# A change to a kernel

A Trainium2 kernel in raw Bass. Each change is traced through the code before it is run; then its result is given, and at the end why.

## The inputs

From the reference program:

~~~python
kernel_name = 'mk_decoder_postln_d1_seqx_r8_5469e0'
~~~

The reference program's inputs, by name, type and shape:

~~~text
x: float32 [16, 64, 512]
ctx_4096: float32 [16, 64, 512]
L0_attn_Wq: float32 [512, 512]
L0_attn_Wk: float32 [512, 128]
L0_attn_Wv: float32 [512, 128]
L0_attn_Wo: float32 [512, 512]
L0_xattn_Wq: float32 [512, 64]
L0_xattn_Wkv: float32 [1024, 64]
L0_xattn_Wout: float32 [64, 512]
L0_xattn_b_out: float32 [64]
L0_xattn_g: float32 [1, 64, 1]
L0_ffn_gate_w: float32 [16, 512]
L0_ffn_bias: float32 [16]
L0_ffn_Wg: float32 [16, 256, 512]
L0_ffn_Wu: float32 [16, 256, 512]
L0_ffn_Wd: float32 [16, 512, 256]
L0_ffn_Sg: float32 [256, 512]
L0_ffn_Su: float32 [256, 512]
L0_ffn_Sd: float32 [512, 256]
~~~

## The kernel

This version passes the check below. Parts that the changes do not touch are left out, as marked.

~~~python
from contextlib import ExitStack
import concourse.bass as bass
import concourse.mybir as mybir
import numpy as np
F32, F16, BF16, U32 = mybir.dt.float32, mybir.dt.float16, mybir.dt.bfloat16, mybir.dt.uint32
ALU = mybir.AluOpType
ACT = mybir.ActivationFunctionType
AX = mybir.AxisListType
B, S, H = 16, 64, 512
PAIRS = B // 2
HC = H // 128
NHQ, NHKV, D = 32, 8, 16
# ... lines 13 to 15 left out
E, TOPK, I = 16, 4, 256
EPS = 1e-5
WS = 64.0
NEG = -1e30
BLOCKS = B * S * TOPK // 256 + E
# ... lines 21 to 26 left out
def decoder_layer(nc, d):
    ctx = ExitStack()
    with ctx:
        def sb(name, shape, dt=F32):
            return ctx.enter_context(nc.sbuf_tensor(name, shape, dt))
# ... lines 32 to 34 left out
        def sem(name):
            return ctx.enter_context(nc.semaphore(name))
        ident = sb("ident", [128, 128])
        eps = sb("eps", [128, 1])
        gbias = sb("gbias", [128, E])
        xres = sb("xres", [128, PAIRS, H])
# ... lines 41 to 44 left out
        before = sb("before", [128, E, E])
# ... lines 46 to 127 left out
        py = px[:].rearrange("p (i c) -> p i c", i=2)
        pzt = pf[:, 0:256]
        s_const, s_wraw, s_wqkv, s_wh, s_wl = (sem(n) for n in ("s_const", "s_wraw", "s_wqkv", "s_wh", "s_wl"))
        s_setv, s_setp, s_seta = sem("s_setv"), sem("s_setp"), sem("s_seta")
        s_ld_xt, s_ld_x, s_ld_c, s_ld_ct = (sem(n) for n in ("s_ld_xt", "s_ld_x", "s_ld_c", "s_ld_ct"))
        s_xh, s_xl, s_qkv, s_rope, s_vbd = (sem(n) for n in ("s_xh", "s_xl", "s_qkv", "s_rope", "s_vbd"))
        s_qkt, s_qts, s_kbd, s_sc = (sem(n) for n in ("s_qkt", "s_qts", "s_kbd", "s_sc"))
        s_amax, s_asub, s_aexp, s_asum, s_arec = (sem(n) for n in ("s_amax", "s_asub", "s_aexp", "s_asum", "s_arec"))
        s_anorm, s_pt, s_pts, s_pv, s_ot, s_wo = (sem(n) for n in ("s_anorm", "s_pt", "s_pts", "s_pv", "s_ot", "s_wo"))
        s_ln1, s_rs1 = sem("s_ln1"), sem("s_rs1")
        s_ch, s_cl, s_x1h, s_x1l = (sem(n) for n in ("s_ch", "s_cl", "s_x1h", "s_x1l"))
        s_kmm, s_kmax, s_kneg, s_kexp, s_ktr, s_kts = (sem(n) for n in ("s_kmm", "s_kmax", "s_kneg", "s_kexp", "s_ktr", "s_kts"))
        s_kx, s_kxs, s_m, s_krec, s_mts = (sem(n) for n in ("s_kx", "s_kxs", "s_m", "s_krec", "s_mts"))
        s_qmm, s_qmax, s_qsub, s_qexp, s_qsum, s_qrec = (sem(n) for n in ("s_qmm", "s_qmax", "s_qsub", "s_qexp", "s_qsum", "s_qrec"))
        s_qnorm, s_qtr, s_xq = (sem(n) for n in ("s_qnorm", "s_qtr", "s_xq"))
        s_fin, s_oc, s_osq, s_var, s_vln, s_rst = (sem(n) for n in ("s_fin", "s_oc", "s_osq", "s_var", "s_vln", "s_rst"))
        s_ln2, s_rs2, s_x2st, s_x2t, s_xfh, s_xfl, s_gate, s_score = (
            sem(n) for n in ("s_ln2", "s_rs2", "s_x2st", "s_x2t", "s_xfh", "s_xfl", "s_gate", "s_score"))
        s_y2 = sem("s_y2")
        s_zero, s_ldsh, s_x2w = sem("s_zero"), sem("s_ldsh"), sem("s_x2w")
        s_out = [sem(f"s_out{i}") for i in range(4)]
        s_route, s_gu, s_sg, s_z, s_zt, s_zh, s_zl, s_y, s_acc = (
            sem(n) for n in ("s_route", "s_gu", "s_sg", "s_z", "s_zt", "s_zh", "s_zl", "s_y", "s_acc"))
        s_stat3, s_rs3, s_norm3 = sem("s_stat3"), sem("s_rs3"), sem("s_norm3")
# ... lines 152 to 173 left out
        with nc.Block() as block:
            @block.sync
            def _(sp):
                def load_xt(j):
                    if due(j):
                        sp.wait_ge(s_xl, j)
                    sp.dma_start(xt_st[:], d["xt"][bass.ds(j, 1)].rearrange("o p c t -> (o p) c t")).then_inc(s_ld_xt, 16)
                def load_x(j):
                    if due(4 * j - 3):
                        sp.wait_ge(s_ln1, 4 * j - 3)
                    sp.dma_start(x_st[:], d["x"][bass.ds(j, 1)].rearrange("o p h -> (o p) h")).then_inc(s_ld_x, 16)
                def load_c(j):
                    if due(2 * j):
                        sp.wait_ge(s_cl, 2 * j)
                    sp.dma_start(ctx_st[:], d["ctx"][bass.ds(j, 1)].rearrange("o p h -> (o p) h")).then_inc(s_ld_c, 16)
                def load_ct(j):
                    if due(j):
                        sp.wait_ge(s_kx, j)
                    sp.dma_start(ctxt_st[:], d["ctxt"][bass.ds(j, 1)].rearrange("o p c t -> (o p) c t")).then_inc(s_ld_ct, 16)
# ... lines 193 to 199 left out
                def store_x2(j):
# ... lines 201 to 203 left out
                    sp.dma_start(x2_rows[bass.ds(128 * j, 128)], xres[:, bass.ds(j, 1), :].rearrange("p o h -> p (o h)")).then_inc(s_x2w, 16)
# ... lines 205 to 229 left out
            def _(pe):
# ... lines 231 to 382 left out
                def gate(j):
# ... lines 384 to 386 left out
                    for i, (x, w) in enumerate(parts):
                        for c in range(HC):
                            mm = pe.matmul(pf[:, 0:E], x[:, bass.ds(j, 1), c, :].rearrange("p o t -> p (o t)"), w[:, c, :],
# ... lines 390 to 438 left out
            def _(act):
# ... lines 440 to 444 left out
                def values(j):
# ... lines 446 to 448 left out
                    for b in range(2):
                        for g in range(2):
                            act.activation(vbd[64 * g:64 * g + 64, b, :, g, :],
                                           pa[64 * b:64 * b + 64, 640:768].rearrange("p (a g d) -> p a g d", a=4, g=2)[:, :, g, :],
                                           ACT.Copy, scale=1 / WS).then_inc(s_vbd, 1)
# ... lines 454 to 459 left out
                def a_exp(j, b):
                    act.wait_ge(s_asub, 2 * j + b + 1)
                    act.activation(prob[:, b], prob[:, b], ACT.Exp, scale=D ** -0.5).then_inc(s_aexp, 1)
# ... lines 463 to 477 left out
                def root1(j):
                    act.wait_ge(s_ln1, 4 * j + 3)
                    act.activation(ln1[:], mv1[:, 1:2], ACT.Ln, bias=eps[:]).then_inc(s_rs1, 1)
                    act.wait_ge(s_rs1, 2 * j + 1)
                    act.activation(rstd1[:], ln1[:], ACT.Exp, scale=-0.5).then_inc(s_rs1, 1)
# ... lines 483 to 487 left out
                def split_x1(j, b):
# ... lines 489 to 491 left out
                    act.activation(xs[64 * b:64 * b + 64, b, :],
                                   xres[64 * b:64 * b + 64, bass.ds(j, 1), :].rearrange("p o h -> p (o h)"),
                                   ACT.Copy).then_inc(s_x1h, 1)
                def k_exp(j, u):
# ... lines 496 to 502 left out
                    act.activation(k_e[:, u % 2, :], pk[:, 0:512], ACT.Exp, bias=kmx[:, u:u + 1], scale=-1.0,
# ... lines 504 to 517 left out
                def q_exp(j, u):
                    act.wait_ge(s_qsub, 8 * j + u + 1)
                    act.activation(q_e[:, u % 2, :], q_e[:, u % 2, :], ACT.Exp, scale=1 / WS).then_inc(s_qexp, 1)
# ... lines 521 to 528 left out
                def centre(j):
# ... lines 530 to 532 left out
                    act.activation(oc[:], pf[:], ACT.Identity, bias=bc[:]).then_inc(s_oc, 1)
                    act.wait_ge(s_oc, j + 1)
                    act.activation(osq[:], oc[:], ACT.Square).then_inc(s_osq, 1)
                def root_o(j):
                    act.wait_ge(s_var, j + 1)
                    act.activation(ort[:], pf[:], ACT.Ln, bias=eps[:]).then_inc(s_vln, 1)
                    act.wait_ge(s_vln, j + 1)
                    act.activation(ort[:], ort[:], ACT.Exp, scale=-0.5).then_inc(s_rst, 1)
                def root2(j):
                    act.wait_ge(s_ln2, 4 * j + 3)
                    act.activation(ln2[:], mv2[:, 1:2], ACT.Ln, bias=eps[:]).then_inc(s_rs2, 1)
                    act.wait_ge(s_rs2, 2 * j + 1)
                    act.activation(rstd2[:], ln2[:], ACT.Exp, scale=-0.5).then_inc(s_rs2, 1)
                def x2t_hi(j):
                    act.wait_ge(s_x2t, j + 1)
                    act.activation(xf_h[:, bass.ds(j, 1)].rearrange("p o c t -> p (o c t)"), pf[:], ACT.Copy).then_inc(s_xfh, 1)
                def score_out(j):
                    act.wait_ge(s_gate, j + 1)
                    act.activation(score[:, bass.ds(j, 1), :].rearrange("p o e -> p (o e)"), pf[:, 0:E], ACT.Copy,
                                   scale=-1 / WS).then_inc(s_score, 1)
                def setup():
                    act.wait_ge(s_wraw, 16 * len(RAW))
                    act.activation(xwq_h[:], xw_in[:, 0, :], ACT.Copy, scale=WS).then_inc(s_seta, 1)
                    act.activation(xwk_h[:], xw_in[:, 1, :], ACT.Copy, scale=-1.0).then_inc(s_seta, 1)
                    act.activation(gw_h[:], gw_in[:], ACT.Copy, scale=WS).then_inc(s_seta, 1)
# ... lines 558 to 626 left out
                for c in range(0, HC, 2):
                    act.activation(wqkv_h[:, c:c + 2, :], w_in[:, c:c + 2, :], ACT.Copy, scale=WS).then_inc(s_wh, 1)
                walk(act, attention, iteration)
            @block.vector
            def _(dve):
                def rotate(j):
# ... lines 633 to 637 left out
                    dve.tensor_tensor(qk_cos[:].rearrange("p a b c -> p a (b c)"), qk.rearrange("p a b c -> p a (b c)"),
                                      rope[:, 0, :].unsqueeze(1).to_broadcast([128, n, 16]), ALU.mult).then_inc(s_rope, 1)
                    for half in range(2):
                        dve.tensor_tensor(qk_sin[:, :, half, :], qk[:, :, 1 - half, :],
                                          rope[:, 1, 8 * half:8 * half + 8].unsqueeze(1).to_broadcast([128, n, 8]),
                                          ALU.mult).then_inc(s_rope, 1)
                    dve.wait_ge(s_rope, 4 * j + 3)
                    dve.tensor_tensor(qk_cos[:], qk_cos[:], qk_sin[:], ALU.add).then_inc(s_rope, 1)
                def key_blocks(j):
# ... lines 647 to 649 left out
                    dve.tensor_tensor(kbd[:],
                                      pa[:, 768:896].rearrange("p (b m) -> p b m", b=2).unsqueeze(2).to_broadcast([128, 2, NHKV, S]),
                                      kmask[:].unsqueeze(1).unsqueeze(3).to_broadcast([128, 2, NHKV, S]), ALU.mult).then_inc(s_kbd, 1)
                def a_softmax(j, b):
# ... lines 654 to 659 left out
                    dve.tensor_tensor(prob[:, b], sc, amax[:, b, :].unsqueeze(2).to_broadcast([128, 16, S]),
                                      ALU.subtract).then_inc(s_asub, 1)
                def a_total(j, b):
                    dve.wait_ge(s_aexp, 2 * j + b + 1)
                    dve.tensor_reduce(asum[:, b, :], prob[:, b], AX.X, ALU.add).then_inc(s_asum, 1)
# ... lines 665 to 668 left out
                def norm1_stats(j):
                    dve.wait_ge(s_wo, j + 1)
                    dve.wait_ge(s_ld_x, 16 * (j + 1))
                    dve.tensor_tensor(y1[:], pa[:, 512:1024], x_st[:], ALU.add).then_inc(s_ln1, 1)
                    dve.wait_ge(s_ln1, 4 * j + 1)
                    dve.bn_stats(st1[:], y1[:]).then_inc(s_ln1, 1)
                    dve.wait_ge(s_ln1, 4 * j + 2)
                    dve.memset(pause[:], 0.0)
                    dve.bn_aggr(mv1[:], st1[:]).then_inc(s_ln1, 1)
                def norm1(j):
                    dve.wait_ge(s_rs1, 2 * j + 2)
                    dve.tensor_scalar(xres[:, bass.ds(j, 1), :].rearrange("p o h -> p (o h)"), y1[:], mv1[:, 0:1], rstd1[:],
                                      ALU.subtract, ALU.mult).then_inc(s_ln1, 1)
# ... lines 682 to 686 left out
                def q_max(j, u):
# ... lines 688 to 693 left out
                    dve.tensor_tensor(q_e[:, u % 2, :].rearrange("p (h d) -> p h d", d=XD), q,
                                      qmx[:, u, :].unsqueeze(2).to_broadcast([128, XH, XD]), ALU.subtract).then_inc(s_qsub, 1)
                def q_total(j, u):
                    dve.wait_ge(s_qexp, 8 * j + u + 1)
                    dve.tensor_reduce(qsum[:, u, :], q_e[:, u % 2, :].rearrange("p (h d) -> p h d", d=XD), AX.X,
                                      ALU.add).then_inc(s_qsum, 1)
# ... lines 700 to 708 left out
                def m_out(j):
# ... lines 710 to 713 left out
                    dve.scalar_tensor_tensor(m_t[:].rearrange("p t b o -> p (t b) o"),
                                             pf[:].rearrange("p (g o) -> p g o", o=XD), XD ** -0.5,
                                             krec[:].rearrange("p t b -> p (t b)").unsqueeze(2).to_broadcast([128, 8, XD]),
                                             ALU.mult, ALU.mult).then_inc(s_mts, 1)
                def norm2_stats(j):
                    dve.wait_ge(s_rst, j + 1)
                    dve.scalar_tensor_tensor(y2[:], oc[:], xvec[:, 1:2], ort[:], ALU.mult, ALU.mult).then_inc(s_ln2, 1)
                    dve.wait_ge(s_ln2, 4 * j + 1)
                    dve.tensor_tensor(y2[:], y2[:], xres[:, bass.ds(j, 1), :].rearrange("p o h -> p (o h)"),
                                      ALU.add).then_inc(s_y2, 1)
                    dve.wait_ge(s_y2, j + 1)
                    dve.bn_stats(st2[:], y2[:]).then_inc(s_ln2, 1)
                    dve.wait_ge(s_ln2, 4 * j + 2)
                    dve.memset(pause[:], 0.0)
                    dve.bn_aggr(mv2[:], st2[:]).then_inc(s_ln2, 1)
                def norm2(j):
# ... lines 730 to 732 left out
                    dve.tensor_scalar(x2_st[:], y2[:], mv2[:, 0:1], rstd2[:], ALU.subtract, ALU.mult).then_inc(s_ln2, 1)
                def x2t_lo(j):
                    dve.wait_ge(s_xfh, j + 1)
                    dve.tensor_tensor(xf_l[:, bass.ds(j, 1)].rearrange("p o c t -> p (o c t)"), pf[:],
                                      xf_h[:, bass.ds(j, 1)].rearrange("p o c t -> p (o c t)"), ALU.subtract).then_inc(s_xfl, 1)
                def setup():
# ... lines 739 to 742 left out
                    dve.tensor_reduce(bmean[:], xvec[:, 2:2 + XD], AX.X, ALU.add).then_inc(s_setv, 1)
                    dve.wait_ge(s_seta, SETA)
                    for raw, hi, lo in ((xw_in[:, 0, :], xwq_h[:], xwq_l[:]), (gw_in[:], gw_h[:], gw_l[:])):
                        dve.scalar_tensor_tensor(lo, raw, WS, hi, ALU.mult, ALU.subtract).then_inc(s_setv, 1)
                    dve.scalar_tensor_tensor(xwk_l[:], xw_in[:, 1, :], -1.0, xwk_h[:], ALU.mult, ALU.subtract).then_inc(s_setv, 1)
                def setup_values():
                    dve.wait_ge(s_setp, 1)
                    dve.tensor_reduce(pmean[:], pf[:].rearrange("p (h o) -> p h o", o=XD), AX.X, ALU.add).then_inc(s_setv, 1)
                    dve.scalar_tensor_tensor(bc[:], bmean[:], -1 / XD, xvec[:, 0:1], ALU.mult, ALU.add).then_inc(s_setv, 1)
                    dve.wait_ge(s_setv, 11)
                    dve.tensor_scalar(pmean[:], pmean[:], 1 / XD, None, ALU.mult).then_inc(s_setv, 1)
                    dve.wait_ge(s_setv, 13)
                    for b in range(2):
                        rows = slice(64 * b, 64 * b + 64)
                        dve.tensor_tensor(pbd[rows, :, b, :], pf[rows, :].rearrange("p (h o) -> p h o", o=XD),
                                          pmean[rows, :].unsqueeze(2).to_broadcast([64, XH, XD]), ALU.subtract).then_inc(s_setv, 1)
# ... lines 759 to 810 left out
                dve.memset(eps[:], EPS).then_inc(s_setv, 1)
                for c in range(0, HC, 2):
                    dve.wait_ge(s_wh, c // 2 + 1)
                    dve.scalar_tensor_tensor(wqkv_l[:, c:c + 2, :], w_in[:, c:c + 2, :], WS, wqkv_h[:, c:c + 2, :],
                                             ALU.mult, ALU.subtract).then_inc(s_wl, 1)
                walk(dve, attention, iteration)
            @block.gpsimd
            def _(pool):
                def a_norm(j, b):
                    pool.wait_ge(s_arec, 2 * j + b + 1)
                    pool.tensor_tensor(prob[:, b], prob[:, b], arec[:, b, :].unsqueeze(2).to_broadcast([128, 16, S]),
                                       ALU.mult).then_inc(s_anorm, 1)
                def q_norm(j, u):
                    pool.wait_ge(s_qrec, 8 * j + u + 1)
                    q = q_e[:, u % 2, :].rearrange("p (h d) -> p h d", d=XD)
                    pool.tensor_tensor(q, q, qrec[:, u, :].unsqueeze(2).to_broadcast([128, XH, XD]),
                                       ALU.mult).then_inc(s_qnorm, 1)
                def keep_x2(j):
                    pool.wait_ge(s_ln2, 4 * j + 4)
                    pool.wait_ge(s_x2t, j + 1)
                    pool.tensor_copy(xres[:, bass.ds(j, 1), :].rearrange("p o h -> p (o h)"), x2_st[:]).then_inc(s_x2st, 1)
                def split_x(j):
# ... lines 833 to 836 left out
                    pool.tensor_tensor(xt_l[:], xt_st[:], xt_h[:], ALU.subtract).then_inc(s_xl, 1)
                def split_c(j, b):
# ... lines 839 to 841 left out
                    pool.tensor_tensor(cs[64 - 64 * b:128 - 64 * b, b, :], ctx_st[64 * b:64 * b + 64, :],
                                       cs[64 * b:64 * b + 64, b, :], ALU.subtract).then_inc(s_cl, 1)
                def split_x1(j, b):
# ... lines 845 to 847 left out
                    pool.tensor_tensor(xs[64 - 64 * b:128 - 64 * b, b, :],
                                       xres[64 * b:64 * b + 64, bass.ds(j, 1), :].rearrange("p o h -> p (o h)"),
                                       xs[64 * b:64 * b + 64, b, :], ALU.subtract).then_inc(s_x1l, 1)
# ... lines 851 to 905 left out
        st3 = sb("st3", [128, PAIRS, 6])
        mv3 = sb("mv3", [128, PAIRS, 2])
        ln3 = sb("ln3", [128, PAIRS, 1])
        rstd3 = sb("rstd3", [128, PAIRS, 1])
        y3 = sb("y3", [128, 4, H])
        SLOT, GUC = WEXP // 6, 4 * I * HC // 2
        gu_raw = sb("gu_raw", [128, 2, GUC])
        dn_raw = sb("dn_raw", [128, 2, WEXP - GUC])
        sh_h = sb("sh_h", [128, WEXP], F16)
        sh_l = sb("sh_l", [128, WEXP], F16)
        tri = sb("tri", [128, 128], F16)
        count = sb("count", [128, 128])
        token = sb("token", [128, PAIRS])
        ones = sb("ones", [128, 128], F16)
        sel = sb("sel", [128, PAIRS, E], F16)
        mask = sb("mask", [128, PAIRS, TOPK, E])
        top = sb("top", [128, PAIRS, 8])
        top_e = sb("top_e", [128, PAIRS, 8], U32)
        top_f = sb("top_f", [128, PAIRS, 8])
        count_h = sb("count_h", [128, 128], F16)
        pick = sb("pick", [128, PAIRS, TOPK, E])
        blocks = sb("blocks", [128, E])
        begin = sb("begin", [128, E])
        end = sb("end", [128, E])
        by_pair = sb("by_pair", [128, E])
        pairs_f = sb("pairs_f", [128, 1])
        pairs_i = sb("pairs_i", [128, 1], mybir.dt.int32)
        wk = sb("wk", [128, PAIRS, TOPK])
        posk = sb("posk", [128, PAIRS, TOPK])
        basek = sb("basek", [128, PAIRS, TOPK])
        tile_in = sb("tile_in", [128, PAIRS, TOPK])
        lane = sb("lane", [128, PAIRS, TOPK])
# ... lines 938 to 943 stand in the diff
        row_i = sb("row_i", [128, BLOCKS], U32)
        ids = sb("ids", [128, TILES], U32)
        at_w = sb("at_w", [128, 4], U32)
        at_x = sb("at_x", [128, 4], U32)
        xg = sb("xg", [128, 4, H])
        xg_h = sb("xg_h", [128, 2, HC, 128], F16)
        xg_l = sb("xg_l", [128, 2, HC, 128], F16)
        ysb = sb("ysb", [128, 2, H])
        yg = sb("yg", [128, 8, H])
        s_tab, s_sco, s_shh, s_shl, s_pos, s_ids = (
            sem(n) for n in ("s_tab", "s_sco", "s_shh", "s_shl", "s_pos", "s_ids"))
        h_gu, h_sg, h_z, h_zt, h_zh, h_zl, h_y = (sem(n) for n in ("h_gu", "h_sg", "h_z", "h_zt", "h_zh", "h_zl", "h_y"))
# ... lines 956 to 966 stand in the diff
        def pairs_of_blocks(eng):
            return eng.value_load(pairs_i[0:1, 0:1], min_val=0, max_val=BLOCKS // 4) + BLOCKS // 4
        with nc.Block() as block:
            @block.sync
            def _(sp):
                for name, tile in (("tri", tri), ("count", count), ("token", token)):
                    sp.dma_start(tile[:], d[name]).then_inc(s_tab, 16)
                sp.wait_ge(s_route, PAIRS_STEP)
                n = pairs_of_blocks(sp)
                with sp.Fori(0, n) as p:
                    for q in range(4):
                        sp.wait_ge(s_yo, 4 * p + q + 1)
                        sp.dma_start(y_rows[bass.ds(512 * p + 128 * q, 128)], ysb[:, q % 2]).then_inc(s_sty[q % 2], 16)
                for i in range(PAIRS):
                    sp.wait_ge(s_norm3, i + 1)
                    sp.dma_start(d["out"][i], y3[:, i % 4]).then_inc(s_out[i % 4], 16)
                for sent in s_out:
                    sp.wait_ge(sent, 16 * (PAIRS // 4))
            @block.tensor
            def _(pe):
                def shared(tiles):
                    first, behind = tiles[0], tiles[-1] + 1
                    for i in range(first, behind + 2):
                        if i < behind:
                            if i >= 2:
                                pe.wait_ge(h_z, i - 1)
                            for n, (x, w) in enumerate(((xf_h, sh_h), (xf_h, sh_l), (xf_l, sh_h))):
                                for c in range(HC):
                                    mm = pe.matmul(pgu[:, i % 2, :], x[:, i, c, :], w[:, 512 * c:512 * c + 512],
                                                   start=(n == 0 and c == 0), stop=(n == 2 and c == HC - 1))
                            mm.then_inc(h_gu, 1)
                        if first < i <= behind:
                            pe.wait_ge(h_z, i)
                            if i >= 2:
                                pe.wait_ge(h_zl, i - 1)
                            for c in range(2):
                                mm = pe.transpose(pzt[:, 128 * c:128 * c + 128], z[:, (i - 1) % 2, 128 * c:128 * c + 128], ident[:])
                            mm.then_inc(h_zt, 1)
                        if i >= first + 2:
                            pe.wait_ge(h_zl, i - 1)
                            if i >= 4:
                                pe.wait_ge(s_acc, i - 3)
                            for n, (x, w) in enumerate(((z_h, sh_h), (z_h, sh_l), (z_l, sh_h))):
                                for c in range(2):
                                    mm = pe.matmul(py[:, i % 2, :], x[:, i % 2, c, :], w[:, 2048 + 512 * c:2560 + 512 * c],
                                                   start=(n == 0 and c == 0), stop=(n == 2 and c == 1))
                            mm.then_inc(h_y, 1)
# ... lines 1014 to 1023 left out
                shared(EARLY)
                for k in range(PAIRS * TOPK):
                    if k % (PAIRS * TOPK // 2) == 0:
                        pe.wait_ge(s_put, 2 + k // (PAIRS * TOPK // 2))
                    if k % TOPK == 0:
                        pe.wait_ge(s_put_act, k // TOPK + 1)
                    mm = pe.matmul(pa[:, 1024:1024 + TILES], at_lane[:, k, :], at_tile[:, k, :],
                                   start=(k == 0), stop=(k == PAIRS * TOPK - 1))
# ... lines 1032 to 1083 left out
                pe.wait_ge(s_acc, len(EARLY))
# ... lines 1085 to 1100 left out
                shared(LATE)
            @block.scalar
            def _(act):
                act.wait_ge(s_route, 2)
                act.activation(score[:], score[:], ACT.Exp).then_inc(s_sco, 1)
                act.wait_ge(s_ldsh, 16)
                for lo, hi in SHARED:
                    act.activation(sh_h[:, lo:hi], sh_raw[:, lo:hi], ACT.Copy, scale=WS).then_inc(s_shh, 1)
                def shared(tiles):
                    first, behind = tiles[0], tiles[-1] + 1
                    for i in range(first, behind + 1):
                        if i < behind:
                            act.wait_ge(h_gu, i + 1)
                            if i >= 2:
                                act.wait_ge(h_z, i - 1)
                            act.activation(sg[:, i % 2, :], pgu[:, i % 2, 0:I], ACT.Silu, scale=1 / WS).then_inc(h_sg, 1)
                        if i > first:
                            act.wait_ge(h_zt, i)
                            if i >= 3:
                                act.wait_ge(h_y, i - 2)
                            act.activation(z_h[:, (i - 1) % 2].rearrange("p c t -> p (c t)"), pzt[:], ACT.Copy).then_inc(h_zh, 1)
                shared(EARLY)
                act.wait_ge(s_put, 1)
                for i in range(PAIRS):
                    part = at_tile[:, TOPK * i:TOPK * i + TOPK].rearrange("p k t -> p (k t)")
                    act.activation(part, part, ACT.Copy, scale=token[:, i:i + 1]).then_inc(s_put_act, 1)
                def split_gu(s, piece):
                    lo, hi = PIECES[piece]
                    act.activation(w_h[:, s, lo:hi], gu_raw[:, s, lo:hi], ACT.Copy, scale=WS).then_inc(s_guh, 1)
                def split_dn(s):
                    act.activation(w_h[:, s, GUC:WEXP], dn_raw[:, s], ACT.Copy, scale=WS).then_inc(s_dnh, 1)
# ... lines 1132 to 1135 left out
                def out(q):
                    act.activation(ysb[:, (q + 1) % 2], py[:, (q + 1) % 2, :], ACT.Copy, scale=1 / (WS * ZS)).then_inc(s_yo, 1)
                def pair(p, first, last):
                    for q in range(4):
# ... lines 1140 to 1173 left out
                        act.activation(sg[:, q % 2, :], pgu[:, q % 2, 0:I], ACT.Silu, scale=1 / WS).then_inc(s_sg, 1)
# ... lines 1175 to 1177 left out
                                act.wait_ge(s_y, 4 * p + q - 2)
                            turned(q)
                act.wait_ge(s_route, PAIRS_STEP)
                n = pairs_of_blocks(act)
                act.wait_ge(h_z, len(EARLY))
                act.wait_ge(h_y, len(EARLY))
                act.wait_ge(s_xt, 1)
                split_x(0)
                act.wait_ge(s_ldgu[0], 16)
                split_gu(0, 0)
                split_gu(0, 1)
                pair(0, True, False)
                with act.Fori(1, n - 1) as p:
                    pair(p, False, False)
                pair(n - 1, False, True)
                act.wait_ge(s_zt, 4 * n)
                act.wait_ge(s_y, 4 * n - 2)
                turned(0)
                act.wait_ge(s_sty[1], 32 * n - 32)
                out(0)
                act.wait_ge(s_y, 4 * n - 1)
                act.wait_ge(s_sty[0], 32 * n - 16)
                out(1)
                act.wait_ge(s_y, 4 * n)
                act.wait_ge(s_sty[1], 32 * n - 16)
# ... lines 1203 to 1213 stand in the diff
                def step(ins):
                    nonlocal steps
                    ins.then_inc(s_route, 1)
                    steps += 1
                    dve.wait_ge(s_route, steps)
                choices = [128, PAIRS, TOPK, E]
                def route(part):
                    if part == 0:
                        step(dve.tensor_scalar(score[:], score[:], 88.0, None, ALU.min))
                        dve.wait_ge(s_sco, 1)
                        step(dve.tensor_scalar(sig[:], score[:], 1.0, None, ALU.add))
                        step(dve.reciprocal(sig[:], sig[:]))
                        step(dve.tensor_tensor(sig[:], sig[:], gbias[:].unsqueeze(1).to_broadcast([128, PAIRS, E]), ALU.add))
                        for i in range(PAIRS):
                            dve.max(top[:, i], sig[:, i]).then_inc(s_max, 1)
                        for i in range(PAIRS):
                            dve.wait_ge(s_max, i + 1)
                            dve.max_index(top_e[:, i], top[:, i], sig[:, i]).then_inc(s_max, 1)
                        dve.wait_ge(s_max, 2 * PAIRS)
                        step(dve.tensor_copy(top_f[:], top_e[:]))
                        dve.wait_ge(s_tab, 48)
                        step(dve.tensor_tensor(mask[:], top_f[:, :, 0:TOPK].unsqueeze(3).to_broadcast(choices),
                                               count[:, 0:E].unsqueeze(1).unsqueeze(2).to_broadcast(choices), ALU.is_equal))
                        step(dve.tensor_tensor(pick[:, :, 0:2, :], mask[:, :, 0:2, :], mask[:, :, 2:4, :], ALU.add))
                        step(dve.tensor_tensor(sel[:], pick[:, :, 0, :], pick[:, :, 1, :], ALU.add))
                        assert steps == SEL_STEP
                    if part == 1:
                        step(dve.tensor_reduce(total[:], top[:, :, 0:TOPK], AX.X, ALU.add))
                        step(dve.tensor_scalar(total[:], total[:], 1e-20, None, ALU.add))
                        step(dve.reciprocal(total[:], total[:]))
                        step(dve.tensor_tensor(wk[:], top[:, :, 0:TOPK], total[:].unsqueeze(2).to_broadcast([128, PAIRS, TOPK]), ALU.mult))
# ... lines 1245 to 1247 left out
                        for k in range(1, B * S // 256):
                            step(dve.scalar_tensor_tensor(blocks[:], pa[:, 512:512 + E], 256.0 * k + 0.5, blocks[:], ALU.is_gt, ALU.add))
                        step(dve.tensor_tensor(earlier[:], before[:], blocks[:].unsqueeze(1).to_broadcast([128, E, E]), ALU.mult))
                        step(dve.tensor_reduce(begin[:], earlier[:], AX.X, ALU.add))
                        step(dve.tensor_tensor(end[:], begin[:], blocks[:], ALU.add))
                        step(dve.tensor_scalar(by_pair[:], count[:, 0:E], 2.0, end[:, E - 1:E], ALU.mult, ALU.is_lt))
                        step(dve.tensor_reduce(pairs_f[:], by_pair[:], AX.X, ALU.add))
                        step(dve.tensor_scalar(pairs_i[:], pairs_f[:], -BLOCKS / 4, None, ALU.add))
# ... lines 1256 to 1258 left out
                        step(dve.tensor_reduce(row_f[:], owner[:], AX.X, ALU.add))
                        step(dve.tensor_scalar(row_f[:], row_f[:], E - 1.0, 128.0, ALU.min, ALU.mult))
                        step(dve.tensor_scalar(row_i[:], row_f[:], token[:, 0:1], None, ALU.add))
                        assert steps == ROWS_STEP
                    if part == 2:
                        step(dve.tensor_tensor(pick[:], mask[:], pa[:, 0:128].rearrange("p (i e) -> p i e", e=E).unsqueeze(2).to_broadcast(choices), ALU.mult))
                        step(dve.tensor_reduce(posk[:], pick[:], AX.X, ALU.add))
                        step(dve.tensor_tensor(pick[:], mask[:], begin[:].unsqueeze(1).unsqueeze(2).to_broadcast(choices), ALU.mult))
                        step(dve.tensor_reduce(basek[:], pick[:], AX.X, ALU.add))
                    if part == 3:
                        step(dve.scalar_tensor_tensor(slot_i[:].rearrange("p (i k) -> p i k", k=TOPK), basek[:], 256.0, posk[:], ALU.mult, ALU.add))
                        step(dve.tensor_scalar(tile_in[:], posk[:], 127.5, None, ALU.is_gt))
                        for k in range(2, PAIRS):
                            step(dve.scalar_tensor_tensor(tile_in[:], posk[:], 128.0 * k - 0.5, tile_in[:], ALU.is_gt, ALU.add))
                        step(dve.scalar_tensor_tensor(lane[:], tile_in[:], -128.0, posk[:], ALU.mult, ALU.add))
                        step(dve.scalar_tensor_tensor(tile_in[:], basek[:], 2.0, tile_in[:], ALU.mult, ALU.add))
                    if part == 4:
                        n = PAIRS * TOPK
# ... lines 1277 to 1279 left out
                    if part == 5:
                        for half in range(2):
                            a, b = PAIRS // 2 * half, PAIRS // 2 * (half + 1)
                            m = PAIRS // 2 * TOPK
                            dve.tensor_tensor(at_lane[:, TOPK * a:TOPK * b], count_h[:].unsqueeze(1).to_broadcast([128, m, 128]),
# ... lines 1285 to 1288 left out
                for c, (lo, hi) in enumerate(SHARED):
                    dve.wait_ge(s_shh, c + 1)
                    dve.scalar_tensor_tensor(sh_l[:, lo:hi], sh_raw[:, lo:hi], WS, sh_h[:, lo:hi],
                                             ALU.mult, ALU.subtract).then_inc(s_shl, 1)
                def shared(i, first, behind):
                    if i < behind:
                        dve.wait_ge(h_sg, i + 1)
                        if i >= 2:
                            dve.wait_ge(h_zt, i - 1)
                        dve.scalar_tensor_tensor(z[:, i % 2, :], pgu[:, i % 2, I:2 * I], ZS / WS, sg[:, i % 2, :],
                                                 ALU.mult, ALU.mult).then_inc(h_z, 1)
                    if first < i <= behind:
                        dve.wait_ge(h_zh, i)
                        dve.tensor_tensor(z_l[:, (i - 1) % 2].rearrange("p c t -> p (c t)"), pzt[:],
                                          z_h[:, (i - 1) % 2].rearrange("p c t -> p (c t)"), ALU.subtract).then_inc(h_zl, 1)
                    if i >= first + 2:
                        dve.wait_ge(h_y, i - 1)
                        dve.scalar_tensor_tensor(xres[:, i - 2, :], py[:, i % 2, :], 1 / (WS * ZS), xres[:, i - 2, :],
                                                 ALU.mult, ALU.add).then_inc(s_acc, 1)
                for part in range(len(EARLY) + 2):
                    shared(part, 0, len(EARLY))
# ... lines 1310 to 1317 left out
                def split_gu(s, piece):
                    lo, hi = PIECES[piece]
                    dve.scalar_tensor_tensor(w_l[:, s, lo:hi], gu_raw[:, s, lo:hi], WS, w_h[:, s, lo:hi],
                                             ALU.mult, ALU.subtract).then_inc(s_gul, 1)
                def split_x(q):
                    dve.tensor_tensor(xg_l[:, q % 2].rearrange("p c t -> p (c t)"), pa[:, XT[q % 2]],
                                      xg_h[:, q % 2].rearrange("p c t -> p (c t)"), ALU.subtract).then_inc(s_gxl, 1)
                def turned(q):
                    dve.tensor_tensor(z_l[:, (q + 1) % 2].rearrange("p c t -> p (c t)"), pzt[:],
                                      z_h[:, (q + 1) % 2].rearrange("p c t -> p (c t)"), ALU.subtract).then_inc(s_zl, 1)
                def pair(p, first, last):
                    for q in range(4):
# ... lines 1330 to 1332 left out
                            split_x(q + 1)
                        if q % 2 == 0:
                            dve.wait_ge(s_dnh, 2 * p + s + 1)
                            dve.scalar_tensor_tensor(w_l[:, s, GUC:WEXP], dn_raw[:, s], WS, w_h[:, s, GUC:WEXP],
                                                     ALU.mult, ALU.subtract).then_inc(s_dnl, 1)
                        if not (last and q >= 2):
                            dve.wait_ge(s_guh, 4 * p + q + 3)
                            split_gu(1 - s, q % 2)
                        dve.wait_ge(s_sg, 4 * p + q + 1)
                        if not (first and q < 2):
                            dve.wait_ge(s_zt, 4 * p + q - 1)
                        dve.scalar_tensor_tensor(z[:, q % 2, :], pgu[:, q % 2, I:2 * I], ZS / WS, sg[:, q % 2, :],
                                                 ALU.mult, ALU.mult).then_inc(s_z, 1)
                        if not (first and q < 1):
                            dve.wait_ge(s_zh, 4 * p + q)
                            turned(q)
                n = pairs_of_blocks(dve)
                dve.wait_ge(s_gxh, 1)
                split_x(0)
                for piece in range(2):
                    dve.wait_ge(s_guh, piece + 1)
                    split_gu(0, piece)
                pair(0, True, False)
                with dve.Fori(1, n - 1) as p:
                    pair(p, False, False)
# ... lines 1358 to 1391 stand in the diff
                    pool.tensor_copy(at_x[:, q:q + 1], ids[:, bass.ds(t, 1)]).then_inc(s_stage, 1)
                    pool.wait_ge(s_stage, count + 1)
                    pool.sem_inc(s_passed, 1)
                    pool.indirect_dma_start(xg[:, q], None, x2_rows, bass.IndirectOffsetOnAxis(ap=at_x[:, q:q + 1], axis=0)).then_inc(s_ldx[q], 16)
                def load_gu(b, s, count):
                    pool.tensor_copy(at_w[:, s:s + 1], row_i[:, bass.ds(b, 1)]).then_inc(s_stage, 1)
                    pool.wait_ge(s_stage, count + 1)
                    pool.sem_inc(s_passed, 1)
                    pool.indirect_dma_start(gu_raw[:, s], None, d["wgu"], bass.IndirectOffsetOnAxis(ap=at_w[:, s:s + 1], axis=0)).then_inc(s_ldgu[s], 16)
                def load_dn(b, s, count):
                    pool.tensor_copy(at_w[:, 2 + s:3 + s], row_i[:, bass.ds(b, 1)]).then_inc(s_stage, 1)
                    pool.wait_ge(s_stage, count + 1)
                    pool.sem_inc(s_passed, 1)
                    pool.indirect_dma_start(dn_raw[:, s], None, d["wdn"], bass.IndirectOffsetOnAxis(ap=at_w[:, 2 + s:3 + s], axis=0)).then_inc(s_lddn[s], 16)
                pool.wait_ge(s_route, ROWS_STEP)
                load_gu(0, 0, 0)
                load_dn(0, 0, 1)
                load_gu(1, 1, 2)
                pool.wait_ge(s_x2w, 16 * PAIRS)
                pool.wait_ge(s_route, TABLES_STEP)
                load_x(0, 0, 3)
                load_x(1, 1, 4)
                load_x(2, 2, 5)
                load_dn(1, 1, 6)
                def pair(p, first):
# ... lines 1417 to 1424 left out
                    pool.sem_inc(s_passed, 1)
                    load_dn(2 * p + 2, 0, 8 * p + 9)
                    pool.wait_ge(s_xt, 4 * p + 1)
                    pool.sem_inc(s_passed, 1)
                    load_x(4 * p + 4, 0, 8 * p + 10)
                    pool.wait_ge(s_gul, 4 * p + 4)
                    pool.sem_inc(s_passed, 1)
                    load_gu(2 * p + 3, 1, 8 * p + 11)
                    pool.wait_ge(s_xt, 4 * p + 2)
                    pool.sem_inc(s_passed, 1)
                    load_x(4 * p + 5, 1, 8 * p + 12)
                    pool.wait_ge(s_dnl, 2 * p + 2)
                    pool.sem_inc(s_passed, 1)
                    load_dn(2 * p + 3, 1, 8 * p + 13)
                    pool.wait_ge(s_xt, 4 * p + 3)
                    pool.sem_inc(s_passed, 1)
                    load_x(4 * p + 6, 2, 8 * p + 14)
                n = pairs_of_blocks(pool)
                pair(0, True)
                with pool.Fori(1, n - 1) as p:
                    pair(p, False)
                pool.wait_ge(s_xt, 4 * n - 4)
                pool.sem_inc(s_passed, 1)
                load_x(4 * n - 1, 3, 8 * n - 1)
                for sent in s_sty:
# ... lines 1450 to 1459 stand in the diff
    cx = i["ctx_4096"].reshape(PAIRS, 128, H)
    wq = i["L0_attn_Wq"].reshape(H, NHKV, REP, D).transpose(0, 2, 1, 3).reshape(H, H)
    wo = i["L0_attn_Wo"].reshape(NHKV, REP, D, H).transpose(1, 0, 2, 3).reshape(REP, 128, H)
    wqkv = np.concatenate([wq, i["L0_attn_Wk"], i["L0_attn_Wv"]], 1)
    xwkv = i["L0_xattn_Wkv"]
    dup = lambda w: np.concatenate([w, w], 0)
    b, g = i["L0_xattn_b_out"], i["L0_xattn_g"].reshape(XD)
    inv = (1.0 / np.float32(10000.0) ** (np.arange(0, D, 2, dtype=np.float32) / D)).astype(np.float32)
    ang = (np.arange(S, dtype=np.float32)[:, None] * inv[None, :]).astype(np.float32)
    cos, sin = np.cos(ang) / np.float32(WS), np.sin(ang) / np.float32(WS)
    rope = np.stack([np.concatenate([cos, cos], 1), np.concatenate([-sin, sin], 1)], 1)
    q = np.arange(S)
    mask_k = np.where(q[None, :] > q[:, None], np.float32(NEG), np.float32(0))[:, None, :].repeat(NHKV, 1)
    mask_q = np.tile(np.eye(S, dtype=np.float32), (1, 2))
    mask_q, mask_k = (np.concatenate([m, np.zeros_like(m)], 0) for m in (mask_q, mask_k))
    wg, wu, wd = (np.concatenate([i["L0_ffn_S" + n][None], i["L0_ffn_W" + n]], 0) for n in "gud")
    gu = np.stack([wg, wu], 1).transpose(0, 3, 1, 2).reshape(E + 1, HC, 128, 2 * I).transpose(0, 2, 1, 3)
    down = wd.transpose(0, 2, 1).reshape(E + 1, I // 128, 128, H).transpose(0, 2, 1, 3)
    gu, down = gu.reshape(E + 1, 128, -1), down.reshape(E + 1, 128, -1)
    return {
        "wgu": c(gu[1:].reshape(E * 128, -1)), "wdn": c(down[1:].reshape(E * 128, -1)), "wsh": c(np.concatenate([gu[0], down[0]], 1)),
        "tri": np.triu(np.ones((128, 128), np.float16), 1),
        "count": c(np.broadcast_to(np.arange(128, dtype=np.float32), (128, 128))),
        "token": c(np.arange(B * S, dtype=np.float32).reshape(PAIRS, 128).T),
        "before": c(np.broadcast_to(np.tril(np.ones((E, E), np.float32), -1), (128, E, E))),
# ... lines 1485 to 1508 left out
~~~

## The check

Each version is built for the chip and then run in the instruction-level simulator with its race detector on. The run must end, and the outputs must be finite and agree with the reference within bounds. A version can fail by a data race, a semaphore race, a deadlock, NaN or inf, wrong values, a read of memory that it has not written, or a refusal by the build. The simulator fills memory that was never written with NaN and refuses most reads of bytes that still belong to an earlier tile.

## Change 1, to the kernel above

~~~diff
--- before.py
+++ after.py
@@ -938,6 +938,7 @@
         slot_i = sb("slot_i", [128, PAIRS * TOPK], U32)
         at_lane = sb("at_lane", [128, PAIRS * TOPK, 128], F16)
         at_tile = sb("at_tile", [128, PAIRS * TOPK, TILES], F16)
+        neg = sb("neg", [128, PAIRS, 1])
         owner = sb("owner", [128, BLOCKS, E])
         earlier = sb("earlier", [128, E, E])
         row_f = sb("row_f", [128, BLOCKS])
@@ -956,11 +957,13 @@
         s_xt, s_gxh, s_gxl, s_guh, s_gul, s_dnh, s_dnl, s_stage, s_yo, s_add = (
             sem(n) for n in ("s_xt", "s_gxh", "s_gxl", "s_guh", "s_gul", "s_dnh", "s_dnl", "s_stage", "s_yo", "s_add"))
         s_ldgu, s_lddn, s_sty = ([sem(f"{n}{i}") for i in range(2)] for n in ("s_ldgu", "s_lddn", "s_sty"))
+        s_neg = sem("s_neg")
         s_max, s_put, s_put_act = (sem(n) for n in ("s_max", "s_put", "s_put_act"))
         s_passed = sem("s_passed")
         s_ldx = [sem(f"s_ldx{i}") for i in range(4)]
         s_yg = [sem(f"s_yg{i}") for i in range(8)]
         EARLY, LATE = range(0, PAIRS // 2), range(PAIRS // 2, PAIRS)
+        LATE_SLOTS = ((4, 5), (6, 7), (8, 9), ())
         SHARED = [(1024 * c, 1024 * (c + 1)) for c in range(3)]
         PIECES = [(0, 512), (512, GUC)]
         XT = [slice(0, 512), slice(512, 1024)]
@@ -1203,11 +1206,17 @@
                 out(2)
                 shared(LATE)
                 act.preload_act_table_set("natural_log_exp_and_others")
-                for i in range(PAIRS):
-                    act.wait_ge(s_stat3, 2 * i + 2)
-                    act.activation(ln3[:, i, :], mv3[:, i, 1:2], ACT.Ln, bias=eps[:]).then_inc(s_rs3, 1)
-                    act.wait_ge(s_rs3, 2 * i + 1)
-                    act.activation(rstd3[:, i, :], ln3[:, i, :], ACT.Exp, scale=-0.5).then_inc(s_rs3, 1)
+                for i in range(PAIRS // 2):
+                    for t in (2 * i, 2 * i + 1):
+                        act.wait_ge(s_stat3, 4 * i + 3 + t % 2)
+                        act.activation(ln3[:, t, :], mv3[:, t, 1:2], ACT.Ln, bias=eps[:]).then_inc(s_rs3, 1)
+                        act.wait_ge(s_rs3, 2 * t + 1)
+                        act.activation(rstd3[:, t, :], ln3[:, t, :], ACT.Exp, scale=-0.5).then_inc(s_rs3, 1)
+                    for t in (2 * i, 2 * i + 1):
+                        act.wait_ge(s_neg, t + 1)
+                        if t >= 4:
+                            act.wait_ge(s_out[t % 4], 16)
+                        act.activation(y3[:, t % 4], xres[:, t, :], ACT.Identity, bias=neg[:, t], scale=rstd3[:, t, :]).then_inc(s_norm3, 1)
             @block.vector
             def _(dve):
                 steps = 0
@@ -1358,34 +1367,28 @@
                 pair(n - 1, False, True)
                 dve.wait_ge(s_zh, 4 * n)
                 turned(0)
-                def norm3(t):
-                    dve.wait_ge(s_rs3, 2 * t + 2)
-                    if t >= 4:
-                        dve.wait_ge(s_out[t % 4], 16)
-                    dve.tensor_scalar(y3[:, t % 4], xres[:, t, :], mv3[:, t, 0:1], rstd3[:, t, :],
-                                      ALU.subtract, ALU.mult).then_inc(s_norm3, 1)
-                shared(len(EARLY), len(EARLY), PAIRS)
-                for i in range(PAIRS):
-                    if len(EARLY) + 1 + i < PAIRS + 2:
-                        shared(len(EARLY) + 1 + i, len(EARLY), PAIRS)
+                for i in range(PAIRS // 2):
+                    for late in LATE_SLOTS[i]:
+                        shared(late, len(EARLY), PAIRS)
                     for k in range(TOPK):
-                        m = TOPK * i + k
-                        dve.wait_ge(s_yg[m % 8], 16 * (m // 8) + 16)
-                        if k > 0:
-                            dve.wait_ge(s_add, m)
-                        else:
-                            dve.wait_ge(s_acc, i + 1)
-                        dve.scalar_tensor_tensor(xres[:, i, :], yg[:, m % 8], wk[:, i, k:k + 1], xres[:, i, :],
-                                                 ALU.mult, ALU.add).then_inc(s_add, 1)
-                    dve.wait_ge(s_add, TOPK * i + TOPK)
-                    dve.bn_stats(st3[:, i, :], xres[:, i, :]).then_inc(s_stat3, 1)
-                    dve.wait_ge(s_stat3, 2 * i + 1)
-                    dve.bn_aggr(mv3[:, i, :], st3[:, i, :]).then_inc(s_stat3, 1)
-                    if i >= len(EARLY) + 1:
-                        norm3(2 * (i - len(EARLY) - 1))
-                        norm3(2 * (i - len(EARLY) - 1) + 1)
-                norm3(PAIRS - 2)
-                norm3(PAIRS - 1)
+                        for t in (2 * i, 2 * i + 1):
+                            m = 8 * i + 2 * k + t % 2
+                            dve.wait_ge(s_yg[m % 8], 16 * i + 16)
+                            if k == 0:
+                                dve.wait_ge(s_acc, t + 1)
+                            else:
+                                dve.wait_ge(s_add, m - 1)
+                            dve.scalar_tensor_tensor(xres[:, t, :], yg[:, m % 8], wk[:, t, k:k + 1], xres[:, t, :],
+                                                     ALU.mult, ALU.add).then_inc(s_add, 1)
+                    for t in (2 * i, 2 * i + 1):
+                        dve.wait_ge(s_add, 8 * i + 7 + t % 2)
+                        dve.bn_stats(st3[:, t, :], xres[:, t, :]).then_inc(s_stat3, 1)
+                    for t in (2 * i, 2 * i + 1):
+                        dve.wait_ge(s_stat3, 4 * i + 1 + t % 2)
+                        dve.bn_aggr(mv3[:, t, :], st3[:, t, :]).then_inc(s_stat3, 1)
+                    for t in (2 * i, 2 * i + 1):
+                        dve.wait_ge(s_rs3, 2 * t + 2)
+                        dve.tensor_scalar(neg[:, t], mv3[:, t, 0:1], rstd3[:, t, :], -1.0, ALU.mult, ALU.mult).then_inc(s_neg, 1)
             @block.gpsimd
             def _(pool):
                 def load_x(t, q, count):
@@ -1450,10 +1453,11 @@
                     pool.wait_ge(sent, 32 * n)
                     pool.sem_inc(s_passed, 1)
                 for m in range(PAIRS * TOPK):
+                    c = TOPK * (m // 8 * 2 + m % 2) + m % 8 // 2
                     if m >= 8:
                         pool.wait_ge(s_add, m - 7)
                     pool.indirect_dma_start(yg[:, m % 8], None, y_rows,
-                                            bass.IndirectOffsetOnAxis(ap=slot_i[:, m:m + 1], axis=0)).then_inc(s_yg[m % 8], 16)
+                                            bass.IndirectOffsetOnAxis(ap=slot_i[:, c:c + 1], axis=0)).then_inc(s_yg[m % 8], 16)
 def layouts(i):
     c = np.ascontiguousarray
     x = i["x"].reshape(PAIRS, 128, H)
~~~

### Trace

1. The diff, in order.
   - Allocations: `neg` [128, 8, 1] F32 is added, along with semaphore `s_neg` and the tuple `LATE_SLOTS = ((4, 5), (6, 7), (8, 9), ())`.
   - Scalar tail: after `shared(LATE)` the loop now runs over 4 couples of t. Each couple does Ln/Exp (`ln3`, `rstd3`, `s_rs3`), then writes `y3[:, t % 4]` from `xres` with `bias=neg`, `scale=rstd3` and increments `s_norm3`.
   - Vector tail: `norm3` is removed. The loop over couples runs the late `shared` parts, 8 interleaved adds (`s_yg`, `s_acc`, `s_add`), the stats (`s_stat3`), a wait on `s_rs3`, then `neg` with `s_neg`.
   - Pool tail: the gather's index column becomes `c`, reading `slot_i[:, c:c + 1]`.

2. `neg` operands. `neg[:, t]` is [128, 1] for both the Vector output and the Scalar bias, and `rstd3[:, t, :]` is [128, 1] for the scale. The Trainium skill's ScalarE page allows [128, 1] pointer operands for bias and scale. Algebra: rstd·x + (−mean·rstd) equals (x − mean)·rstd. The growth is 32 bytes per partition, so space is not a question.

3. Does the gather order match the add order? `c = TOPK * (m // 8 * 2 + m % 2) + m % 8 // 2`. m=0 gives 0 (t 0, k 0); m=1 gives 4 (t 1, k 0); m=7 gives 4+3=7 (t 1, k 3); m=13 gives 4·3+2=14 (t 3, k 2); m=31 gives 4·7+3=31. Vector uses `m = 8 * i + 2 * k + t % 2`: i=1, k=2, t=3 gives 13. They agree.

4. Can a `yg` slot be overwritten early? Pool waits `s_add >= m - 7` before gather m. For m=8 that is 1, so add 0 has finished reading slot 0; for m=31 it is 24, so add 23 is done. The Vector wait on `s_yg[m % 8]` is 16·i+16, and each slot receives one gather per couple, so the count is exact. No second gather into a slot is in flight before its reader has passed.

5. Is the running sum in `xres` ordered? For k>0 the wait is `s_add >= m - 1`, which covers adds 0 to m−2, and add m−2 is the same t's predecessor. Example: t=1, k=1, m=3 waits for 2, covering add 1. For bn_stats, t even waits for 8i+7, covering its last add m=8i+6; t odd waits for 8i+8. Both close. For k=0 the seed is `s_acc >= t + 1`. Couple 2 (t=4, 5) needs 5 and 6, produced by parts 6 and 7 in couple 1. Couple 3 needs 7 and 8, from parts 8 and 9 in couple 2.

6. Stats counts. In couple i, `s_stat3` starts at 4i. The bn_stats bring it to 4i+1 and 4i+2, and the bn_aggr calls wait for exactly those values and bring it to 4i+3 and 4i+4. Scalar waits for 4i+3 and 4i+4. The counts close.

7. The new position of the `s_rs3` wait. Vector ends couple 0 with `dve.wait_ge(s_rs3, 2 * t + 2)` for t=0, that is 2. The printed increments of `s_rs3` are all in the Scalar tail, after its `shared(LATE)`. Question: can Scalar finish `shared(LATE)` while Vector has run only parts 4 and 5?

8. Vector before that wait. EARLY leaves `h_z` at 4. Part 4 waits `h_sg >= 5`, `h_zt >= 3`, and raises `h_z` to 5. Part 5 waits `h_sg >= 6`, `h_zt >= 4`, raises `h_z` to 6, then waits `h_zh >= 5` and raises `h_zl` to 5. Part 6, which would raise `h_z` to 7, belongs to `LATE_SLOTS[1]`, hence to couple 1, later in the Vector stream.

9. TensorE in `shared(LATE)`, first=4, behind=8.
   - i=4: waits `h_z >= 3`, raises `h_gu` to 5.
   - i=5: waits `h_z >= 4`, `h_gu` 6; then `h_z >= 5`, `h_zl >= 4`, `h_zt` 5.
   - i=6: waits `h_z >= 5`, `h_gu` 7; then `h_z >= 6`, `h_zl >= 5`, `h_zt` 6; then `s_acc >= 3`, `h_y` 5.
   - i=7: waits `h_z >= 6`, `h_gu` 8; then `if first < i <= behind: pe.wait_ge(h_z, i)` asks `h_z >= 7`. The value is 6 and it blocks.

10. Scalar in `shared(LATE)`.
    - i=4: `h_gu >= 5`, `h_z >= 3`, `h_sg` 5.
    - i=5: `h_gu >= 6`, `h_z >= 4`, `h_sg` 6; `h_zt >= 5`, `h_y >= 3`, `h_zh` 5.
    - i=6: `h_gu >= 7`, `h_z >= 5`, `h_sg` 7; `h_zt >= 6`, `h_y >= 4`, `h_zh` 6.
    - i=7: `h_gu >= 8`, `h_z >= 6`, `h_sg` 8; then `h_zt >= 7`. TensorE has produced only 6, so Scalar blocks before its first Ln.

11. The cycle. Vector at couple 0 waits for `s_rs3 >= 2` from Scalar. Scalar waits for `h_zt >= 7` from TensorE. TensorE waits for `h_z >= 7` from Vector part 6, which sits behind the blocked wait. The Trainium skill's TensorE page describes the ScalarE and VectorE queues as strict FIFO, and on TensorE only LDWEIGHTS is pulled ahead, so nothing jumps a wait.

12. Did the removed arrangement have this cycle? There `norm3(0)` ran at i=5, while parts 5+i for i=0..4 had already issued parts 5 to 9, with part 4 before the loop. Every late part preceded the first `s_rs3` wait. The new order removes that property.

13. Remaining place: `y3`. Scalar writes slot t % 4 for t≥4 after `s_out[t % 4] >= 16`, and sync stores after `s_norm3 >= i + 1`. The reuse is guarded. `xres` is complete by then through the stats chain.

14. Weighing: data order, indices and operands in the rewritten tail close. The three-engine wait cycle holds on every schedule, since each link is a fixed count. The forecast is that the run stops with Vector, Scalar and TensorE waiting on each other near the end.

Verdict before the run: it deadlocks (chance of passing: 2 in 100).

### Result

The version deadlocked.

~~~text
DeadlockException: Deadlock detected!
simulate(): machine quiescent with 7 timeline(s) still parked — deadlock:
  Core 0: ACT waits for PE, PE waits for DVE, DVE waits for ACT.
  The program has branches, so an instruction said to be still to come may never run.
  Core 0: ACT is stuck at I-4290 (EventSemaphore, just before kernel.py:1124): h_zt (Sem201) is 6 and must be >= 7. PE I-3942 (Matmult, kernel.py:1006) would add 1, but comes 2 instructions after I-3940, where PE is stuck; 1 more instruction would add to it.
  Core 0: PE is stuck at I-3940 (EventSemaphore, just before kernel.py:1006): h_z (Sem200) is 6 and must be >= 7. DVE I-4728 (TensorScalarPtr, kernel.py:1307) would add 1, but comes 3 instructions after I-4723, where DVE is stuck; 1 more instruction would add to it.
  Core 0: DVE is stuck at I-4723 (TensorScalarPtr, kernel.py:1391): s_rs3 (Sem190) is 0 and must be >= 2. ACT I-4297 (Activation, kernel.py:1212) would add 1, but comes 5 instructions after I-4290, where ACT is stuck; 15 more instructions would add to it.
  Core 0: SP is stuck at I-3220 (DMACopy, kernel.py:985): s_norm3 (Sem191) is 0 and must be >= 1. ACT I-4305 (Activation, kernel.py:1219) would add 1, but comes 9 instructions after I-4290, where ACT is stuck; 7 more instructions would add to it.
  Core 0: PL is stuck at I-5195 (RegisterMove, just before kernel.py:1459): s_add (Sem214) is 8 and must be >= 9. DVE I-4742 (TensorScalarPtr, kernel.py:1381) would add 1, but comes 11 instructions after I-4723, where DVE is stuck; 23 more instructions would add to it.
~~~

## Trying a fix

Steps 9 to 11 found this fault: Vector sits at `s_rs3` 0 of 2, Scalar at `h_zt` 6 of 7, TensorE at `h_z` 6 of 7. Scalar's `shared(LATE)` must end first, which takes parts 6 and 7, so both must precede couple 0's `s_rs3` wait.

~~~diff
--- before.py
+++ after.py
@@ -964,5 +964,5 @@
         s_yg = [sem(f"s_yg{i}") for i in range(8)]
         EARLY, LATE = range(0, PAIRS // 2), range(PAIRS // 2, PAIRS)
-        LATE_SLOTS = ((4, 5), (6, 7), (8, 9), ())
+        LATE_SLOTS = ((4, 5, 6, 7), (8, 9), (), ())
         SHARED = [(1024 * c, 1024 * (c + 1)) for c in range(3)]
         PIECES = [(0, 512), (512, GUC)]
~~~

Part 6 raises `h_z` to 7 and part 7 to 8, so TensorE brings `h_zt` to 8 and Scalar, needing only `h_y` 6 more, ends its `shared(LATE)`. Parts 8 and 9 then need only TensorE's `h_y` 7 and 8, whose `s_acc` waits of 5 and 6 parts 6 and 7 meet. Couple 3 still finds `s_acc` 7 and 8. No allocation changes. The remaining risk is a race in the rewritten adds or stats that the deadlock hid; their printed waits close. Chance of passing: 91 in 100.

The patched version passed the check.

The pass confirms that with parts 4 to 7 in couple 0 the run ends and the outputs agree; the patched version was not run on a chip. The patch cures the fault. It gives up spreading parts 6 to 9 over couples 1 and 2. Only the move of parts 6 and 7 breaks the cycle: by the printed waits, parts 8 and 9 could have stayed in couple 2, since Scalar's `shared(LATE)` needs nothing from them (not run). Moving the first `s_rs3` wait behind the late parts is another place. The forecast's "need only" omits part 8's `dve.wait_ge(h_zh, i)`, which Scalar's i=8 satisfies.

## Why change 1 failed

Each engine's stream passes its waits in order, so work behind a blocked wait cannot release it.

The removed code had part 4 before the loop and parts 5 to 9 in i=0..4, while `norm3` first waited on `s_rs3` at i=5. No late part lay behind that wait. A chip would likely hang too (not run), since the Trainium skill's hang page lists an unsatisfiable set of semaphore waits as a cause.

The trace in hindsight. The forecast was right. Steps 8 to 11 decided it, and step 12 correctly names what protected the passing kernel. The failing run confirms that couple 0's eight adds ran, since `s_add` is 8. It stopped too early to settle the gather order, the stats counts and the reuse of `y3` in steps 3 to 6 and 13; the patched version keeps those lines, apart from the couples in which step 5 places parts 6 to 9, and passed the check.

To carry over. When a wait on another engine's result is moved earlier in an in-order stream, or work is moved behind such a wait, list what that engine must finish before it produces the result, and check that none of it needs work that stands behind the wait.
